# Per-batch loading of the transposed input in self-attention, and the issuing queue of the cross-attention constants

A Trainium2 kernel in raw Bass, reviewed for correctness before it was run.

## The reference

~~~python
import numpy as np
import jax
import jax.numpy as jnp
def _softmax(x, axis=-1):
    return jax.nn.softmax(x, axis=axis)
def _gelu(x):
    return jax.nn.gelu(x, approximate=True)
def _silu(x):
    return jax.nn.silu(x)
def _sigmoid(x):
    return jax.nn.sigmoid(x)
def _layernorm(x, axis=-1, eps=1e-05):
    m = jnp.mean(x, axis=axis, keepdims=True)
    v = jnp.var(x, axis=axis, keepdims=True)
    return (x - m) / jnp.sqrt(v + eps)
def _scatter_add(tgt, idx, src, axis=0):
    return tgt.at[idx].add(src)
def _segment_sum(src, seg, n):
    return jax.ops.segment_sum(src, seg, n)
kernel_name = 'mk_decoder_postln_d1_seqx_r4_a0d5a2'
def setup_inputs(seed: int=0):
    np.random.seed(seed)
    _w = jnp.asarray
    def _rec_inputs():
        import jax
        import jax.numpy as jnp
        _rk = jax.random.key(seed)
        x = 7.22e-05 + 1 * jax.random.normal(jax.random.fold_in(_rk, 1), (4, 512, 512), jnp.float32)
        _lenS = 512 - jax.random.randint(jax.random.fold_in(_rk, 7), (4,), 0, max(1, 512 // 4) + 1, jnp.int32)
        _lenS2 = 1024 - jax.random.randint(jax.random.fold_in(_rk, 8), (4,), 0, max(1, 1024 // 4) + 1, jnp.int32)
        _ctx_2048P = jax.random.normal(jax.random.fold_in(_rk, 11), (4, 16, 512), jnp.float32)
        _ctx_2048c = jax.random.dirichlet(jax.random.fold_in(_rk, 511), 0.3 * jnp.ones((16,), jnp.float32), (4, 1024))
        _ctx_2048t = jnp.einsum('bsk,bkd->bsd', _ctx_2048c, _ctx_2048P)
        _ctx_2048t = _ctx_2048t * jax.lax.rsqrt(jnp.mean(jnp.square(_ctx_2048t)) + 1e-12) * 0.953939
        ctx_2048 = 4.13588e-05 + 0.999923 * (_ctx_2048t + 0.3 * jax.random.normal(jax.random.fold_in(_rk, 611), (4, 1024, 512), jnp.float32))
        _validS = jnp.arange(512)[None, :] < _lenS[:, None]
        _validS2 = jnp.arange(1024)[None, :] < _lenS2[:, None]
        _causal = jnp.tril(jnp.ones((512, 512), dtype=bool))
        mask_BxS2_bf1 = jnp.ones((4, 1024), dtype=bool)
        return (x, ctx_2048, mask_BxS2_bf1)
    x, ctx_2048, mask_BxS2_bf1 = _rec_inputs()
    def _L0_attn_setup():
        import jax, jax.numpy as jnp
        import numpy as np
        H = 16
        key = jax.random.key(seed)
        ks = jax.random.split(key, 9)
        L, N, E, I = (512, 2, 512, 512)
        s = 0.02
        return {'query': jax.random.normal(ks[0], (L, N, E), jnp.float32), 'q_proj': jax.random.normal(ks[1], (I, E), jnp.float32) * s, 'q_bias': jax.random.normal(ks[2], (I,), jnp.float32) * s, 'k_proj': jax.random.normal(ks[3], (I, E), jnp.float32) * s, 'k_bias': jax.random.normal(ks[4], (I,), jnp.float32) * s, 'v_proj': jax.random.normal(ks[5], (I, E), jnp.float32) * s, 'v_bias': jax.random.normal(ks[6], (I,), jnp.float32) * s, 'out_proj': jax.random.normal(ks[7], (E, I), jnp.float32) * s, 'out_bias': jax.random.normal(ks[8], (E,), jnp.float32) * s}
    _L0_attn_all = _L0_attn_setup()
    _L0_attn_in = {k: v for k, v in _L0_attn_all.items() if k in ('q_proj', 'q_bias', 'k_proj', 'k_bias', 'v_proj', 'v_bias', 'out_proj', 'out_bias')}
    del _L0_attn_all
    def _L0_xattn_setup():
        import jax, jax.numpy as jnp
        import numpy as np
        import math
        D_MODEL = 512
        N_Q_HEADS = 16
        N_KV_HEADS = 4
        HEAD_DIM = D_MODEL // N_Q_HEADS
        B = 4
        S = 256
        def _alibi_slopes(num_heads):
            n = 2 ** int(math.floor(math.log2(num_heads)))
            m0 = 2.0 ** (-8.0 / n)
            return m0 ** jnp.arange(1, n + 1, dtype=jnp.float32)
        key = jax.random.key(seed)
        ks = jax.random.split(key, 8)
        xavier = lambda k, fi, fo: jax.random.normal(k, (fi, fo), jnp.float32) * math.sqrt(2.0 / (fi + fo))
        return {'query': jax.random.normal(ks[0], (B, S, D_MODEL), jnp.float32), 'key': jax.random.normal(ks[1], (B, S, D_MODEL), jnp.float32), 'value': jax.random.normal(ks[2], (B, S, D_MODEL), jnp.float32), 'mask': jnp.ones((B, S), dtype=bool), 'Wq': xavier(ks[3], D_MODEL, N_Q_HEADS * HEAD_DIM), 'Wk': xavier(ks[4], D_MODEL, N_KV_HEADS * HEAD_DIM), 'Wv': xavier(ks[5], D_MODEL, N_KV_HEADS * HEAD_DIM), 'Wo': xavier(ks[6], D_MODEL, D_MODEL)}
    _L0_xattn_all = _L0_xattn_setup()
    _L0_xattn_in = {k: v for k, v in _L0_xattn_all.items() if k in ('Wq', 'Wk', 'Wv', 'Wo')}
    del _L0_xattn_all
    def _L0_ffn_setup():
        import jax, jax.numpy as jnp
        import numpy as np
        ACT_BITS = 8
        EPS = 1e-05
        def act_quant(x, bits=ACT_BITS):
            qb = float(2 ** (bits - 1))
            scale = qb / jnp.clip(jnp.max(jnp.abs(x), axis=-1, keepdims=True), EPS)
            xq = jnp.clip(jnp.round(x * scale), -qb, qb - 1) / scale
            return x + jax.lax.stop_gradient(xq - x)
        def weight_quant(w):
            scale = 1.0 / jnp.clip(jnp.mean(jnp.abs(w)), EPS)
            wq = jnp.clip(jnp.round(w * scale), -1.0, 1.0) / scale
            return w + jax.lax.stop_gradient(wq - w)
        def fwht(x):
            shape = x.shape
            n = shape[-1]
            x = x.reshape(-1, n)
            h = 1
            while h < n:
                x = x.reshape(-1, n // (2 * h), 2, h)
                a, b = (x[..., 0, :], x[..., 1, :])
                x = jnp.stack([a + b, a - b], axis=-2).reshape(-1, n)
                h *= 2
            return (x * (1.0 / np.sqrt(n)).astype(np.float32)).reshape(shape)
        def bitlinear(x, w):
            return jnp.einsum('bsh,oh->bso', act_quant(x), weight_quant(w))
        def h_bitlinear(x, w):
            return jnp.einsum('bsh,oh->bso', act_quant(fwht(x)), weight_quant(w))
        key = jax.random.key(seed)
        k1, k2, k3, k4 = jax.random.split(key, 4)
        H, I = (512, 2048)
        B, S = (4, 512)
        std_in = 1.0 / np.sqrt(H)
        std_mid = 1.0 / np.sqrt(I)
        return {'x': jax.random.normal(k1, (B, S, H), dtype=jnp.float32), 'w_gate': jax.random.normal(k2, (I, H), dtype=jnp.float32) * std_in, 'w_up': jax.random.normal(k3, (I, H), dtype=jnp.float32) * std_in, 'w_down': jax.random.normal(k4, (H, I), dtype=jnp.float32) * std_mid}
    _L0_ffn_all = _L0_ffn_setup()
    _L0_ffn_in = {k: v for k, v in _L0_ffn_all.items() if k in ('w_gate', 'w_up', 'w_down')}
    del _L0_ffn_all
    return {'x': x, 'ctx_2048': ctx_2048, 'mask_BxS2_bf1': mask_BxS2_bf1, 'L0_attn_q_proj': _L0_attn_in['q_proj'], 'L0_attn_q_bias': _L0_attn_in['q_bias'], 'L0_attn_k_proj': _L0_attn_in['k_proj'], 'L0_attn_k_bias': _L0_attn_in['k_bias'], 'L0_attn_v_proj': _L0_attn_in['v_proj'], 'L0_attn_v_bias': _L0_attn_in['v_bias'], 'L0_attn_out_proj': _L0_attn_in['out_proj'], 'L0_attn_out_bias': _L0_attn_in['out_bias'], 'L0_xattn_Wq': _L0_xattn_in['Wq'], 'L0_xattn_Wk': _L0_xattn_in['Wk'], 'L0_xattn_Wv': _L0_xattn_in['Wv'], 'L0_xattn_Wo': _L0_xattn_in['Wo'], 'L0_ffn_w_gate': _L0_ffn_in['w_gate'], 'L0_ffn_w_up': _L0_ffn_in['w_up'], 'L0_ffn_w_down': _L0_ffn_in['w_down']}
def reference(x, ctx_2048, mask_BxS2_bf1, L0_attn_q_proj, L0_attn_q_bias, L0_attn_k_proj, L0_attn_k_bias, L0_attn_v_proj, L0_attn_v_bias, L0_attn_out_proj, L0_attn_out_bias, L0_xattn_Wq, L0_xattn_Wk, L0_xattn_Wv, L0_xattn_Wo, L0_ffn_w_gate, L0_ffn_w_up, L0_ffn_w_down):
    import jax
    import jax.numpy as jnp
    def _L0_attn_ref(query, q_proj, q_bias, k_proj, k_bias, v_proj, v_bias, out_proj, out_bias):
        import jax, jax.numpy as jnp
        import numpy as np
        H = 16
        L, N, E = query.shape
        h = H
        d = q_proj.shape[0] // h
        scale = d ** (-0.5)
        def split_heads(x):
            return x.reshape(L, N, h, d).transpose(1, 2, 0, 3)
        q = split_heads(query @ q_proj.T + q_bias) * scale
        k = split_heads(query @ k_proj.T + k_bias)
        v = split_heads(query @ v_proj.T + v_bias)
        scores = jnp.einsum('nhld,nhkd->nhlk', q, k)
        causal = jnp.tril(jnp.ones((L, L), dtype=bool))
        scores = jnp.where(causal, scores, jnp.float32(-10000.0))
        attn = jax.nn.softmax(scores, axis=-1)
        ctx = jnp.einsum('nhlk,nhkd->nhld', attn, v)
        ctx = ctx.transpose(2, 0, 1, 3).reshape(L, N, h * d)
        return ctx @ out_proj.T + out_bias
    def _L0_xattn_ref(query, key, value, mask, Wq, Wk, Wv, Wo):
        import jax, jax.numpy as jnp
        import numpy as np
        import math
        D_MODEL = 512
        N_Q_HEADS = 16
        N_KV_HEADS = 4
        HEAD_DIM = D_MODEL // N_Q_HEADS
        B = 4
        S = 256
        def _alibi_slopes(num_heads):
            n = 2 ** int(math.floor(math.log2(num_heads)))
            m0 = 2.0 ** (-8.0 / n)
            return m0 ** jnp.arange(1, n + 1, dtype=jnp.float32)
        b, q_len, d = query.shape
        kv_len = key.shape[1]
        G = N_KV_HEADS
        Hpg = N_Q_HEADS // G
        dh = HEAD_DIM
        Q = (query @ Wq).reshape(b, q_len, G, Hpg, dh)
        K = (key @ Wk).reshape(b, kv_len, G, dh)
        V = (value @ Wv).reshape(b, kv_len, G, dh)
        Q = Q / math.sqrt(dh)
        scores = jnp.einsum('bqghd,bkgd->bghqk', Q, K)
        rel = jnp.arange(kv_len, dtype=jnp.float32)[None, :] - jnp.arange(q_len, dtype=jnp.float32)[:, None]
        m = _alibi_slopes(N_Q_HEADS).reshape(1, G, Hpg, 1, 1)
        scores = scores + m * rel[None, None, None]
        neg = jnp.finfo(scores.dtype).min
        scores = jnp.where(mask[:, None, None, None, :], scores, neg)
        w = jax.nn.softmax(scores, axis=-1)
        out = jnp.einsum('bghqk,bkgd->bqghd', w, V)
        out = out.reshape(b, q_len, G * Hpg * dh)
        return out @ Wo
    def _L0_ffn_ref(x, w_gate, w_up, w_down):
        import jax, jax.numpy as jnp
        import numpy as np
        ACT_BITS = 8
        EPS = 1e-05
        def act_quant(x, bits=ACT_BITS):
            qb = float(2 ** (bits - 1))
            scale = qb / jnp.clip(jnp.max(jnp.abs(x), axis=-1, keepdims=True), EPS)
            xq = jnp.clip(jnp.round(x * scale), -qb, qb - 1) / scale
            return x + jax.lax.stop_gradient(xq - x)
        def weight_quant(w):
            scale = 1.0 / jnp.clip(jnp.mean(jnp.abs(w)), EPS)
            wq = jnp.clip(jnp.round(w * scale), -1.0, 1.0) / scale
            return w + jax.lax.stop_gradient(wq - w)
        def fwht(x):
            shape = x.shape
            n = shape[-1]
            x = x.reshape(-1, n)
            h = 1
            while h < n:
                x = x.reshape(-1, n // (2 * h), 2, h)
                a, b = (x[..., 0, :], x[..., 1, :])
                x = jnp.stack([a + b, a - b], axis=-2).reshape(-1, n)
                h *= 2
            return (x * (1.0 / np.sqrt(n)).astype(np.float32)).reshape(shape)
        def bitlinear(x, w):
            return jnp.einsum('bsh,oh->bso', act_quant(x), weight_quant(w))
        def h_bitlinear(x, w):
            return jnp.einsum('bsh,oh->bso', act_quant(fwht(x)), weight_quant(w))
        gate = bitlinear(x, w_gate)
        up = bitlinear(x, w_up)
        intermediate = jax.nn.silu(gate) * up
        return h_bitlinear(intermediate, w_down)
    x = _layernorm(x + _L0_attn_ref(x, L0_attn_q_proj, L0_attn_q_bias, L0_attn_k_proj, L0_attn_k_bias, L0_attn_v_proj, L0_attn_v_bias, L0_attn_out_proj, L0_attn_out_bias), axis=-1)
    x = _layernorm(x + _L0_xattn_ref(x, ctx_2048, ctx_2048, mask_BxS2_bf1, L0_xattn_Wq, L0_xattn_Wk, L0_xattn_Wv, L0_xattn_Wo), axis=-1)
    x = _layernorm(x + _L0_ffn_ref(x, L0_ffn_w_gate, L0_ffn_w_up, L0_ffn_w_down), axis=-1)
    return x
_drawn_inputs = setup_inputs
def setup_inputs(seed=0):
    import zlib
    import numpy as np
    out = dict(_drawn_inputs(seed))
    spreads = {}
    factors = {'L0_attn_q_proj': 3.892,
     'L0_attn_q_bias': 39.293,
     'L0_attn_k_proj': 3.911,
     'L0_attn_k_bias': 64.0,
     'L0_attn_v_bias': 6.883,
     'L0_attn_out_bias': 3.52}
    for name, (base, spread) in spreads.items():
        noise = np.random.default_rng([zlib.crc32(name.encode()), seed]).standard_normal(out[name].shape)
        drawn = base * np.exp(spread * noise) if base else spread * noise
        out[name] = jnp.asarray(drawn.astype(out[name].dtype))
    for name, factor in factors.items():
        out[name] = (out[name] * factor).astype(out[name].dtype)
    return out
~~~

## The kernel before

This version passed the check below.

Parts that the change does not touch are left out, as marked.

~~~python
import numpy as np
import concourse.bass as bass
from concourse import mybir
from contextlib import ExitStack
F32 = mybir.dt.float32
BF16 = mybir.dt.bfloat16
U8 = mybir.dt.uint8
ACT = mybir.ActivationFunctionType
ALU = mybir.AluOpType
AX = mybir.AxisListType
P = 128
B, S, D = 4, 512, 512
S2 = 1024
H, DH = 16, 32
G = 4
HPG = H // G
I = 2048
KT = D // P
NT = S // P
KVT = S2 // P
MI = I // P
EPS = 1e-5
SCALE = DH ** -0.5
MAGIC = 1.5 * 2.0 ** 23
MASKED = -2.0 ** 100
def self_attention(nc, A, x_sb, ahead):
    with ExitStack() as ctx:
        def sb(name, shape, dt=F32):
            return ctx.enter_context(nc.sbuf_tensor("a_" + name, shape, dt))
        def sem(name):
            return ctx.enter_context(nc.semaphore("a_" + name))
        w_qkv = sb("w_qkv", [P, KT, 3 * D])
        w_out = sb("w_out", [P, KT, D])
        b_qkv = sb("b_qkv", [P, 3 * D])
        b_out = sb("b_out", [P, D])
        ident = ahead["ident"]
        eps = sb("eps", [P, 1])
        xT = sb("xT", [P, KT, B, P])
        xn = sb("xn", [P, B, D])
        qkv = sb("qkv", [P, 3, B, D])
        prod = sb("prod", [P, B, D])
        score = sb("score", [P, B, H])
        e = sb("e", [P, B, H])
        prob = sb("prob", [P, B, H])
        smax = sb("smax", [P, H])
        den = sb("den", [P, H])
        rden = sb("rden", [P, H])
        cx = sb("cx", [P, B, D])
        cxT = sb("cxT", [P, B, KT, P])
        y = sb("y", [P, B, D])
        stats = sb("stats", [P, B, 6])
        mean = sb("mean", [P, B])
        dif = sb("dif", [P, B])
        sq = sb("sq", [P, B])
        var = sb("var", [P, B])
        std = sb("std", [P, B])
        rstd = sb("rstd", [P, B])
        ps_qkv = [ctx.enter_context(nc.psum_tensor(f"a_ps_qkv{n}", [P, D], F32)) for n in range(4)]
        ps_t = ctx.enter_context(nc.psum_tensor("a_ps_t", [P, D], F32))
        ps_o = [ctx.enter_context(nc.psum_tensor(f"a_ps_o{n}", [P, D], F32)) for n in range(2)]
        w_in = [sem(f"w_in{w}") for w in range(3)]
        w_out_in = sem("w_out_in")
        ahead_in = sem("ahead_in")
        consts_in = sem("consts_in")
        xT_in = sem("xT_in")
        xn_in = sem("xn_in")
        eps_set = sem("eps_set")
        qkv_done = sem("qkv_done")
        qkv_taken = sem("qkv_taken")
        score_ready = sem("score_ready")
        exp_done = sem("exp_done")
        ctx_ready = sem("ctx_ready")
        t_done = sem("t_done")
        t_taken = sem("t_taken")
        out_done = sem("out_done")
        out_taken = sem("out_taken")
        var_ready = sem("var_ready")
        std_done = sem("std_done")
        step = sem("step")
        ROWS = 11
        STEPS_ATT = 4 + 3 * (3 + 9)
        STEPS_LN = B * 4 + 1 + B
        NRING = len(ps_qkv)
        block = ctx.enter_context(nc.Block())
        @block.sync
        def _(sp):
            for w in range(3):
                columns = slice(w * D, (w + 1) * D)
                sp.dma_start(w_qkv[:, :, columns], A["w_qkv"].rearrange("(k p) n -> p k n", p=P)[:, :, columns]
                             ).then_inc(w_in[w], 16)
            sp.dma_start(w_out[:], A["w_out"].rearrange("(k p) n -> p k n", p=P)).then_inc(w_out_in, 16)
            sp.wait_ge(qkv_done, 3 * B)
            for name in ("wq", "wk", "wv", "wo"):
                sp.dma_start(ahead[name][:], A[name].rearrange("(k p) n -> p k n", p=P)).then_inc(ahead_in, 16)
            sp.dma_start(ahead["ctxT"][:], A["ctxT"][0:1].rearrange("o (k p) s -> p (o k) s", p=P)).then_inc(ahead_in, 16)
            with sp.Fori(0, NT - 1) as i:
                sp.wait_ge(qkv_done, 3 * B * i + 3 * B)
                sp.dma_start(xT[:], A["xT_t"][bass.ds(i + 1, 1)]
                             .rearrange("o (k p) b t -> p (o k) b t", p=P)).then_inc(xT_in, 16)
                sp.wait_ge(out_taken, B * i + B)
                sp.dma_start(xn[:], A["x_t"][bass.ds(i + 1, 1)].rearrange("o t b c -> t (o b) c")).then_inc(xn_in, 16)
            sp.wait_ge(ahead_in, 16 * 5)
        @block.gpsimd
        def _(pool):
            nc.gpsimd.memset(eps[:], EPS).then_inc(eps_set, 1)
        @block.scalar
        def _(act):
            act.dma_start(xT[:], A["xT_t"][0:1].rearrange("o (k p) b t -> p (o k) b t", p=P)).then_inc(xT_in, 16)
            act.dma_start(xn[:], A["x_t"][0:1].rearrange("o t b c -> t (o b) c")).then_inc(xn_in, 16)
            act.dma_start(b_qkv[:], A["b_qkv"].partition_broadcast(P)).then_inc(consts_in, 16)
            act.dma_start(b_out[:], A["b_out"].partition_broadcast(P)).then_inc(consts_in, 16)
            act.dma_start(ident[:], A["ident"]).then_inc(consts_in, 16)
            def exps(i, b):
                act.wait_ge(score_ready, (B - 1) * i + b)
                nc.scalar.activation(e[:, 0:b + 1, :], score[:, 0:b + 1, :], ACT.Exp, scale=SCALE).then_inc(exp_done, 1)
            def transposed(i):
                for b in range(B):
                    act.wait_ge(t_done, B * i + b + 1)
                    if not isinstance(i, int):
                        act.wait_ge(out_done, B * i)
                    nc.scalar.copy(cxT[:, b], ps_t[:].rearrange("p (k t) -> p k t", k=KT)).then_inc(t_taken, 1)
            def stds(i):
                if isinstance(i, int) and i == 0:
                    act.wait_ge(eps_set, 1)
                act.wait_ge(var_ready, i + 1)
                nc.scalar.activation(std[:], var[:], ACT.Sqrt, bias=eps[:, 0:1], scale=1.0 / D).then_inc(std_done, 1)
            act.wait_ge(eps_set, 1)
            for b in range(1, B):
                exps(0, b)
            transposed(0)
            exps(1, 1)
            stds(0)
            exps(1, 2)
            exps(1, 3)
            with act.Fori(2, NT) as i:
                transposed(i - 1)
                exps(i, 1)
                stds(i - 1)
                exps(i, 2)
                exps(i, 3)
            act.wait_ge(t_done, 0 + 1)
            for b in range(B):
                act.wait_ge(t_done, B * (NT - 1) + b + 1)
                act.wait_ge(out_done, B * (NT - 1))
                nc.scalar.copy(cxT[:, b], ps_t[:].rearrange("p (k t) -> p k t", k=KT)).then_inc(t_taken, 1)
            stds(NT - 1)
        @block.tensor
        def _(pe):
            def project(i, b, first=False):
                for w in range(3):
                    n = 3 * b + w
                    if not first or n >= NRING:
                        pe.wait_ge(qkv_taken, 3 * B * i + n - NRING + 1)
                    if first and b == 0:
                        pe.wait_ge(w_in[w], 16)
                    for k in range(KT):
                        last = nc.tensor.matmul(slot(i, n), xT[:, k, b, :], w_qkv[:, k, w * D:(w + 1) * D],
                                                start=k == 0, stop=k == KT - 1)
                    last.then_inc(qkv_done, 1)
            def slot(i, n):
                return ps_qkv[n % 4][:]
            def transpose(i):
                for b in range(B):
                    pe.wait_ge(ctx_ready, B * i + b + 1)
                    if b or not (isinstance(i, int) and i == 0):
                        pe.wait_ge(t_taken, B * i + b)
                    for k in range(KT):
                        last = nc.tensor.transpose(ps_t[:, k * P:(k + 1) * P], cx[:, b, k * P:(k + 1) * P], ident[:])
                    last.then_inc(t_done, 1)
            def output(i):
                for b in range(B):
                    pe.wait_ge(t_taken, B * i + b + 1)
                    if b >= 2 or not (isinstance(i, int) and i == 0):
                        pe.wait_ge(out_taken, B * i + b - 1)
                    for k in range(KT):
                        last = nc.tensor.matmul(ps_o[b % 2][:], cxT[:, b, k, :], w_out[:, k, :],
                                                start=k == 0, stop=k == KT - 1)
                    last.then_inc(out_done, 1)
            pe.wait_ge(xT_in, 16)
            for b in range(B):
                project(0, b, True)
            pe.wait_ge(consts_in, 48)
            pe.wait_ge(w_out_in, 16)
            pe.wait_ge(xT_in, 32)
            project(1, 0)
            transpose(0)
            project(1, 1)
            output(0)
            project(1, 2)
            project(1, 3)
            with pe.Fori(2, NT) as i:
                pe.wait_ge(xT_in, 16 * i + 16)
                project(i, 0)
                transpose(i - 1)
                project(i, 1)
                output(i - 1)
                project(i, 2)
                project(i, 3)
            transpose(NT - 1)
            output(NT - 1)
        @block.vector
        def _(dve):
            done = [0]
            start = [0]
            def link(ins):
                done[0] += 1
                ins.then_inc(step, 1)
                dve.wait_ge(step, start[0] + done[0])
            def count(ins, other):
                ins.then_inc(other, 1)
            def row(i, b, first=False):
                for w in range(3):
                    n = 3 * b + w
                    dve.wait_ge(qkv_done, 3 * B * i + n + 1)
                    nc.vector.tensor_tensor(qkv[:, w, b, :], ps_qkv[n % 4][:], b_qkv[:, w * D:(w + 1) * D],
                                            ALU.add).then_inc(qkv_taken, 1)
                dve.wait_ge(qkv_taken, 3 * B * i + 3 * b + 3)
                q, k, v = (qkv[:, w] for w in range(3))
                if not first:
                    dve.wait_ge(t_done, B * i)
                if b == 0:
                    nc.vector.tensor_copy(cx[:, 0, :], v[:, 0, :]).then_inc(ctx_ready, 1)
                    return
                n = b + 1
                pr = prod[:, 0:n, :]
                sc = score[:, 0:n, :]
                link(nc.vector.tensor_tensor(pr, k[:, 0:n, :], q[:, b:b + 1, :].broadcast_to([P, n, D]), ALU.mult))
                link(nc.vector.tensor_reduce(out=sc, in_=pr.rearrange("p n (h d) -> p n h d", d=DH), axis=AX.X,
# ... lines 229 to 245 left out
            def norm(i):
                dve.wait_ge(xn_in, 16 * i + 16)
                for b in range(B):
                    dve.wait_ge(out_done, B * i + b + 1)
                    nc.vector.tensor_tensor(y[:, b, :], ps_o[b % 2][:], xn[:, b, :], ALU.add).then_inc(out_taken, 1)
                    dve.wait_ge(out_taken, B * i + b + 1)
                    link(nc.vector.tensor_tensor(y[:, b, :], y[:, b, :], b_out[:], ALU.add))
                    link(nc.vector.bn_stats(stats[:, b, :], y[:, b, :]))
# ... lines 254 to 262 left out
                for b in range(B):
                    link(nc.vector.tensor_scalar(
                        x_sb[:, bass.ds(B * i + b, 1), :].rearrange("p o c -> p (o c)"), y[:, b, :],
                        mean[:, b:b + 1], rstd[:, b:b + 1], ALU.subtract, ALU.mult))
            dve.wait_ge(consts_in, 48)
            for b in range(B):
                row(0, b, True)
# ... lines 270 to 279 left out
            start0 = start[0] + per
            with dve.Fori(2, NT) as i:
                start[0] = start0 + (i - 2) * per
                done[0] = 0
# ... lines 284 to 287 left out
MASK_ROW = 9
# ... lines 289 to 314 left out
HALF_HEADS = H // 2
BPU = 2 * KVT
BLOCKS = G * BPU
MX = HALF_HEADS * NT * 2
MX_SPAN = 24
MX_FROM = (BLOCKS // 2 + 4, 5)
STD_SLOT = 8
RING = 4
SPLITS = [("K", 0), ("K", 1)] + [("Q", g) for g in range(G)]
FIRST = [("K", 0, 0), ("K", 1, 0)] + [("T", t, 0) for t in range(NT)] + [("Q", g, 0) for g in range(G)] \
    + [("V", c, 0) for c in range(2)]
CONSTS = 7
def cross_attention(nc, A, x_sb, ahead):
    with ExitStack() as ctx:
        def sb(name, shape, dt=F32):
            return ctx.enter_context(nc.sbuf_tensor("c_" + name, shape, dt))
        def sem(name):
            return ctx.enter_context(nc.semaphore("c_" + name))
        wq, wk, wv, wo, ident, ctxT = (ahead[name] for name in ("wq", "wk", "wv", "wo", "ident", "ctxT"))
        ident_b = sb("ident_b", [P, P], BF16)
        ones = sb("ones", [P, DH])
        eps = sb("eps", [P, 1])
        mask = sb("mask", [B, S2], U8)
        mask_b = sb("mask_b", [B, S2], BF16)
        mask_rows = nc.dram_tensor("mask_rows", [B, S2], BF16, kind="Internal").ap()
        xcur = sb("xcur", [P, NT, D])
        xT = sb("xT", [P, KT, S])
        y = xT
        full = sb("full", [P, 2, S])
        q_hi = sb("q_hi", [P, G, S], BF16)
# ... lines 345 to 350 left out
        v = sb("v", [P, KVT, P])
        q1 = sb("q1", [P, 2, HALF_HEADS, S], BF16)
        q2 = sb("q2", [P, 2, HALF_HEADS, S], BF16)
        k1 = sb("k1", [P, 2, 2, S2], BF16)
        k2 = sb("k2", [P, 2, 2, S2], BF16)
        probs = sb("probs", [P, RING, 2 * S])
        acc = sb("acc", [P, HPG, S])
# ... lines 358 to 371 left out
        ps_s = [ctx.enter_context(nc.psum_tensor(f"c_ps_s{n}", [P, 2 * S], F32)) for n in range(2)]
        ps_mx = [ctx.enter_context(nc.psum_tensor(f"c_ps_mx{n}", [P, S], F32)) for n in range(2)]
        ps_pv = ctx.enter_context(nc.psum_tensor("c_ps_pv", [P, S], F32))
        ps_job = ctx.enter_context(nc.psum_tensor("c_ps_job", [P, S], F32))
        consts_in = sem("consts_in")
        ctx_in = sem("ctx_in")
        q2_zeroed = sem("q2_zeroed")
# ... lines 379 to 402 left out
        ADDS = G * (KVT - 2) * 2
        TURNS = ("first", "middle", "last")
        SLOTS = {turn: cross_schedule(turn) for turn in TURNS}
        JOBS = {turn: job_numbers(SLOTS[turn]) for turn in TURNS}
        PRE = len(FIRST) + 1
# ... lines 408 to 414 left out
        def projected(b, kind, n):
            return FIRST.index((kind, n, 0)) if isinstance(b, int) and b == 0 else job(b - 1, (kind, n, 0))
        def summed_group(b, u):
            if u < G - 1:
                return job(b, ("den", u, "now"))
            return job(b, ("den", u, "end")) if turn_of(b) == "last" else job(b + 1, ("den", u, "before"))
        def block_of(n):
            return n // BPU, n % BPU // 2, n % 2
        def add_of(n):
            u, kt, p = block_of(n)
            return ((KVT - 2) * 2) * u + 2 * (max(kt, 1) - 1) + p + 1
        block = ctx.enter_context(nc.Block())
        @block.sync
        def _(sp):
            def load(b):
                sp.dma_start(ctxT[:], A["ctxT"][bass.ds(b, 1)].rearrange("o (k p) s -> p (o k) s", p=P)).then_inc(ctx_in, 16)
                src = x_sb[:].rearrange("p (t b) d -> p t b d", b=B)[:, :, bass.ds(b, 1), :].rearrange("p t o d -> p t (o d)")
                sp.dma_start(xcur[:], src).then_inc(ctx_in, 16)
            def stack(b, half):
                for q_dst, k_dst, q_parts, k_parts, done in ((q1, k1, (q_hi, q_hi, q_mid), (k_hi, k_mid, k_hi), stack1_in),
                                                             (q2, k2, (q_mid, q_hi, q_lo), (k_mid, k_lo, k_hi), stack2_in)):
                    for r in range(3):
                        rows = slice(32 * r, 32 * r + 32)
                        for j in range(HPG):
                            dst = q_dst[rows, half].rearrange("p (g j) s -> p g j s", j=HPG)[:, :, j, :]
                            sp.dma_start(dst, q_parts[r][32 * j:32 * j + 32, 2 * half:2 * half + 2, :]).then_inc(done[half], 16)
                        for g in range(2):
                            at = 32 * (2 * half + g)
                            sp.dma_start(k_dst[rows, half, g, :], k_parts[r][at:at + 32, :]).then_inc(done[half], 16)
                    if q_dst is q1:
                        for g in range(2):
                            sp.dma_start(k1[96 + MASK_ROW:97 + MASK_ROW, half, g, :],
                                         mask_rows[bass.ds(b, 1), :]).then_inc(done[half], 16)
            def send_max(b, half, last=False):
                for h in range(HALF_HEADS):
                    sp.dma_start(q2[96:99, half, h, :], mx_rows[3 * h:3 * h + 3, half, :]).then_inc(max_in[half], 16)
            sp.wait_ge(q2_zeroed, 1)
            sp.wait_ge(consts_in, 16 * CONSTS)
            sp.wait_ge(mask_ready, 1)
            sp.dma_start(mask_rows, mask_b[:]).then_inc(mask_stored, 16)
            sp.wait_ge(mask_stored, 16)
            sp.wait_ge(split_ready, 4)
            stack(0, 0)
            sp.wait_ge(job_taken, PRE)
            send_max(0, 0)
            def batch(b):
                later = not isinstance(b, int)
                last = turn_of(b) == "last"
                value = sp.snap if later else (lambda count: count)
                loads_used = value(projected(b, "V", 1) + 1)
                scores_before = value(BLOCKS * b)
                rows_1 = value(job(b, ("ext", 1, 0)) + 1)
                this = value(b)
                if not last:
                    following = value(b + 1)
                    parts_next = value(6 * b + 12)
                    scores_half = value(BLOCKS * b + BLOCKS // 2)
                    rows_0 = value(job(b, ("ext", 0, 0)) + 1)
                    sp.wait_ge(job_done, loads_used)
                    load(following)
                if later or b:
                    sp.wait_ge(s_done, scores_before)
                else:
                    sp.wait_ge(split_ready, 6)
                stack(this, 1)
                sp.wait_ge(job_taken, rows_1)
                send_max(this, 1)
                if not last:
                    sp.wait_ge(s_done, scores_half)
                    sp.wait_ge(split_ready, parts_next)
                    stack(following, 0)
                    sp.wait_ge(job_taken, rows_0)
                    send_max(following, 0)
            batch(0)
            with sp.Fori(1, B - 1) as b:
                batch(b)
            batch(B - 1)
        @block.gpsimd
        def _(pool):
            nc.gpsimd.memset(q2[96:128], 0.0).then_inc(q2_zeroed, 1)
            pool.wait_ge(q2_zeroed, 1)
            def batch(b):
                for n in range(BLOCKS):
                    u, kt, p = block_of(n)
                    if kt in (0, KVT - 1):
                        continue
                    pool.wait_ge(exp_done, BLOCKS * b + n + 1)
                    to = acc[:, 2 * p:2 * p + 2, :]
                    p_new = probs[:, n % RING, :].rearrange("p (h s) -> p h s", h=2)
                    if kt == 1:
                        if p == 0 and u:
                            pool.wait_ge(job_done, summed_group(b, u - 1) + 1)
                        elif p == 0 and turn_of(b) != "first":
                            pool.wait_ge(job_done, job(b, ("den", G - 1, "before")) + 1)
                        old = probs[:, (n - 2) % RING, :].rearrange("p (h s) -> p h s", h=2)
                    else:
                        pool.wait_ge(summed, ADDS * b + add_of(n) - 2)
                        old = to
                    nc.gpsimd.tensor_tensor(to, old, p_new, ALU.add).then_inc(summed, 1)
            batch(0)
            with pool.Fori(1, B - 1) as b:
                batch(b)
            batch(B - 1)
        @block.scalar
        def _(act):
            act.dma_start(ident_b[:], A["ident_b"]).then_inc(consts_in, 16)
            act.dma_start(mask[:], A["mask"]).then_inc(consts_in, 16)
            act.dma_start(q1[96:128].rearrange("p a h s -> p (a h) s"), A["q_ext"]).then_inc(consts_in, 16)
            for half in range(2):
                act.dma_start(k1[96:128, half], A["k1_ext"]).then_inc(consts_in, 16)
                act.dma_start(k2[96:128, half], A["k2_ext"]).then_inc(consts_in, 16)
            def take(kind, n, at, after_copy=None, after_norms=None):
                act.wait_ge(job_done, at + 1)
                if kind == "T":
                    if n == 0 and after_norms is not None:
                        act.wait_ge(x_ready, NT * after_norms)
                    nc.scalar.copy(xT[:, :, n * P:(n + 1) * P],
                                   ps_job[:].rearrange("p (k t) -> p k t", k=KT)).then_inc(job_taken, 1)
                elif kind == "V":
                    if after_copy is not None:
                        act.wait_ge(v_ready, after_copy)
                    nc.scalar.copy(v_next[:, 4 * n:4 * n + 4, :],
                                   ps_job[:].rearrange("p (k c) -> p k c", k=4)).then_inc(job_taken, 1)
                elif kind == "ext":
                    nc.scalar.copy(mx_rows[:, n, :], ps_job[:].bitcast(BF16)[0:3 * HALF_HEADS, 0:S]).then_inc(job_taken, 1)
            def take_parts(b, kind, n, at):
                act.wait_ge(job_done, at + 1)
                s = SPLITS.index((kind, n))
                if not (isinstance(b, int) and b == 0 and s < 2):
                    act.wait_ge(split_ready, 6 * b + s - 1)
                scale = SCALE if kind == "Q" else 1.0
                hi = q_hi[:, n, :] if kind == "Q" else k_hi[:, n * S:(n + 1) * S]
                if s == 0 and not (isinstance(b, int) and b == 0):
                    act.wait_ge(stack2_in[1], S2_IN * b)
                    act.wait_ge(stack1_in[1], S1_IN * b)
                nc.scalar.activation(full[:, s % 2, :], ps_job[:], ACT.Copy, scale=scale).then_inc(full_ready, 1)
                nc.scalar.activation(hi, ps_job[:], ACT.Copy, scale=scale).then_inc(job_taken, 1)
            def take_v(b):
                if not isinstance(b, int) or b:
                    act.wait_ge(job_taken, projected(b, "V", 1) + 1)
                nc.scalar.copy(v[:], v_next[:]).then_inc(v_ready, 1)
            def side(b, slot):
                for kind, n, m in SLOTS[turn_of(b)][slot]:
                    if kind in ("Q", "K"):
                        take_parts(b + 1, kind, n, job(b, (kind, n, m)))
                    elif kind in ("T", "V"):
                        take(kind, n, job(b, (kind, n, m)), b + 1,
# ... lines 562 to 614 left out
            batch(0)
            with act.Fori(1, B - 1) as b:
                batch(b)
            batch(B - 1)
        @block.tensor
        def _(pe):
            def do_job(b, kind, n, at):
# ... lines 622 to 630 left out
                elif kind == "Q":
                    for k in range(KT):
                        i = nc.tensor.matmul(ps_job[:], wq[:, k, n * P:(n + 1) * P], xT[:, k, :], start=k == 0, stop=k == KT - 1)
                elif kind == "K":
                    for k in range(KT):
# ... lines 636 to 642 left out
                elif kind == "ext":
                    pe.wait_ge(mx_split_ready, (2 * b + 1) if n == 0 else 2 * b + 2)
                    for t in range(NT):
                        i = nc.tensor.transpose(ps_job[:].bitcast(BF16)[0:3 * HALF_HEADS, t * P:(t + 1) * P],
                                                mx_split[:, t * HALF_HEADS:(t + 1) * HALF_HEADS, :]
                                                .rearrange("p h s -> p (h s)"), ident_b[:])
                elif kind == "den":
                    pe.wait_ge(summed, ADDS * b + (KVT - 2) * 2 * (n + 1))
# ... lines 651 to 662 left out
            def maxima(b, half, m):
# ... lines 664 to 667 left out
                if m >= 2 or not (isinstance(b, int) and b == 0 and half == 0):
                    pe.wait_ge(mx_taken, seq - 1)
                nc.tensor.matmul(ps_mx[m % 2][:], q1[:, half, h, t * P:(t + 1) * P], k1[:, half, h // HPG, c * S:(c + 1) * S],
                                 start=True, stop=True).then_inc(mx_done, 1)
            def some_maxima(b, slot, first, end):
# ... lines 673 to 692 left out
            def batch(b):
                for n in range(BLOCKS):
# ... lines 695 to 702 left out
                    for jj in range(2):
                        h = (u % 2) * HPG + 2 * p + jj
                        nc.tensor.matmul(ps_s[n % 2][:, jj * S:(jj + 1) * S], k1[:, half, u % 2, kt * P:(kt + 1) * P],
                                         q1[:, half, h, :], start=True, stop=False)
                        i = nc.tensor.matmul(ps_s[n % 2][:, jj * S:(jj + 1) * S], k2[:, half, u % 2, kt * P:(kt + 1) * P],
                                             q2[:, half, h, :], start=False, stop=True)
                        if jj:
# ... lines 710 to 720 left out
            for at, (kind, n, m) in enumerate(FIRST):
                do_job(0, kind, n, at)
            pe.wait_ge(consts_in, 16 * CONSTS)
            pe.wait_ge(small_set, 2)
            for m in range(MX):
                maxima(0, 0, m)
            do_job(0, "ext", 0, len(FIRST))
            batch(0)
            with pe.Fori(1, B - 1) as b:
                batch(b)
            batch(B - 1)
        @block.vector
        def _(dve):
# ... lines 734 to 773 left out
            def x_of(b, t):
                return x_sb[:, bass.ds(t * B + b, 1), :].rearrange("p o d -> p (o d)")
            def residual(b, t):
                at = job(b, ("out", t, "end")) if turn_of(b) == "last" else job(b + 1, ("out", t, "before"))
# ... lines 778 to 818 left out
            def batch(b):
                for n in range(BLOCKS + 1):
                    side(b, n)
            dve.wait_ge(consts_in, 16 * CONSTS)
            nc.vector.memset(eps[:], EPS).then_inc(small_set, 1)
            nc.vector.memset(ones[:], 1.0).then_inc(small_set, 1)
            nc.vector.tensor_scalar(mask_b[:], mask[:], -MASKED, MASKED, ALU.mult, ALU.add).then_inc(mask_ready, 1)
            for kind, n, m in FIRST:
                if kind in ("Q", "K"):
# ... lines 828 to 835 left out
            per = 6 + 2 * 6 + 2 * 4 + NT
            with dve.Fori(1, B - 1) as b:
                start[0] = first + (b - 1) * per
                done[0] = 0
# ... lines 840 to 844 left out
def quantize_weights(nc, A, w_sb, w_mean):
    with ExitStack() as ctx:
        def sb(name, shape, dt=F32):
            return ctx.enter_context(nc.sbuf_tensor("w_" + name, shape, dt))
        def sem(name):
            return ctx.enter_context(nc.semaphore("w_" + name))
        N = D * I // P
# ... lines 852 to 855 left out
        ps = ctx.enter_context(nc.psum_tensor("w_ps", [P, 512], F32))
# ... lines 857 to 901 left out
def feed_forward(nc, A, x_sb, w_sb, w_mean, out):
    with ExitStack() as ctx:
        def sb(name, shape, dt=F32):
            return ctx.enter_context(nc.sbuf_tensor("f_" + name, shape, dt))
        def sem(name):
            return ctx.enter_context(nc.semaphore("f_" + name))
        TILES = NT * B
        CH = I // D
        w_gate, w_up = (w_sb[m][:].rearrange("p (k n) -> p k n", k=KT) for m in range(2))
        w_down = w_sb[2][:].rearrange("p (m n) -> p m n", m=MI)
        ident = sb("ident", [P, P])
        ident_b = sb("ident_b", [P, P], BF16)
        had = sb("had", [P, P])
        magic = sb("magic", [P, 1])
# ... lines 916 to 951 left out
        ps_g = ctx.enter_context(nc.psum_tensor("f_ps_g", [P, D], F32))
        ps_u = ctx.enter_context(nc.psum_tensor("f_ps_u", [P, D], F32))
        ps_y = ctx.enter_context(nc.psum_tensor("f_ps_y", [P, I], F32))
        ps_job = [ctx.enter_context(nc.psum_tensor(f"f_ps_job{n}", [P, D], F32)) for n in range(2)]
        consts_in = sem("consts_in")
        small_set = sem("small_set")
        xq_ready = sem("xq_ready")
# ... lines 959 to 976 left out
        SMALL = 10
        block = ctx.enter_context(nc.Block())
        LAST_TURNS = 2
        def turns(engine, turn):
            turn(0)
            with engine.Fori(1, TILES // 2 - LAST_TURNS) as i:
                turn(i)
            for i in range(TILES // 2 - LAST_TURNS, TILES // 2):
                turn(i)
        FILL = 3
        BANK = {"mixed": (0, 1, 0, 1), "x": (0,), "y": (1, 0), "down": (1,)}
# ... lines 988 to 999 left out
        def _(sp):
            sp.dma_start(ident[:], A["ident"]).then_inc(consts_in, 16)
            sp.dma_start(ident_b[:], A["ident_b"]).then_inc(consts_in, 16)
            sp.dma_start(had[:], A["had"]).then_inc(consts_in, 16)
            with sp.Fori(0, NT) as t:
                for b in range(B):
                    p = b % 2
                    sp.wait_ge(res_ready, B * t + b + 1)
                    sp.dma_start(out[b].rearrange("(t p) d -> t p d", p=P)[bass.ds(t, 1)].rearrange("o p d -> p (o d)"),
                                 res[:, p, :]).then_inc(stored[p], 16)
            for p in range(2):
# ... lines 1011 to 1112 left out
        def _(pe):
# ... lines 1114 to 1125 left out
            def transpose_x(j, p, segment=None):
# ... lines 1127 to 1131 left out
                for k in range(KT):
                    i = nc.tensor.transpose(bank("x")[:].bitcast(BF16)[:, k * P:(k + 1) * P],
                                            xq[:, p, k * P:(k + 1) * P], ident_b[:])
                i.then_inc(job_done, 1)
            def project(j, p, at):
# ... lines 1137 to 1170 left out
            def down(j):
                pe.wait_ge(yq_ready, j + 1)
                for n in range(2):
                    bank_free(j, "y", n)
                    for k in range(MI // 2):
                        m = MI // 2 * n + k
                        i = nc.tensor.transpose(bank("y", n)[:].bitcast(BF16)[:, k * P:(k + 1) * P],
                                                yq[:, m * P:(m + 1) * P], ident_b[:])
                    i.then_inc(job_done, 1)
                bank_free(j, "down")
# ... lines 1181 to 1186 left out
            def turn(i):
                for p in range(2):
# ... lines 1189 to 1195 left out
                    down(j)
            pe.wait_ge(consts_in, 48)
            for j in range(2):
                transpose_x(j, j)
# ... lines 1200 to 1203 left out
        def _(dve):
# ... lines 1205 to 1209 left out
            def x_of(j):
                return x_sb[:, bass.ds(j, 1), :].rearrange("p o d -> p (o d)") if not isinstance(j, int) else x_sb[:, j, :]
            def quantize_x(j, p):
                c = slice(p, p + 1)
# ... lines 1214 to 1312 left out
            PER_TURN = 2 * (4 + 1 + 5)
            with dve.Fori(1, TILES // 2 - LAST_TURNS) as i:
                turn(i)
            assert done[0] == PER_TURN
# ... lines 1317 to 1320 left out
def build(nc, A, out):
    with ExitStack() as ctx:
        x_sb = ctx.enter_context(nc.sbuf_tensor("x_sb", [P, NT * B, D], F32))
        with ExitStack() as until_cross:
            ahead = {name: until_cross.enter_context(nc.sbuf_tensor(name, [P] + shape, F32)) for name, shape in
# ... lines 1326 to 1329 left out
        w_sb = [ctx.enter_context(nc.sbuf_tensor(f"w_{n}", [P, D * I // P], BF16)) for n in ("gate", "up", "down")]
        w_mean = ctx.enter_context(nc.sbuf_tensor("w_mean", [P, 3], F32))
        quantize_weights(nc, A, w_sb, w_mean)
        feed_forward(nc, A, x_sb, w_sb, w_mean, out)
def kernel(**inputs):
    import numpy as _np
    import concourse.bacc as _bacc
    from concourse import mybir as _mybir
    from concourse.bass_utils import run_bass_kernel_spmd as _run
    g = {k: _np.asarray(v) for k, v in inputs.items()}
    x = g["x"]
    arrays = {
        "xT_t": x.transpose(2, 0, 1).reshape(D, B, NT, P).transpose(2, 0, 1, 3),
        "x_t": x.reshape(B, NT, P, D).transpose(1, 2, 0, 3),
        "w_qkv": _np.concatenate([g[f"L0_attn_{n}_proj"].T for n in "qkv"], axis=1),
        "b_qkv": _np.concatenate([g[f"L0_attn_{n}_bias"] for n in "qkv"]),
# ... lines 1346 to 1354 left out
    slopes = ((2.0 ** (-8.0 / H)) ** _np.arange(1, H + 1)).astype(_np.float32)
    q_ext = _np.zeros((32, H, S), bf16)
    k1_ext = _np.zeros((32, 2, S2), bf16)
    k2_ext = _np.zeros((32, 2, S2), bf16)
    of_query = parts(-slopes[:, None] * _np.arange(S, dtype=_np.float32))
    for n, part in enumerate(parts(slopes)):
        q_ext[n] = q_ext[3 + n] = part[:, None]
        q_ext[6 + n] = of_query[n]
    keys = _np.arange(S2)
    k1_ext[0:3] = keys // 8 * 8
    k1_ext[3:6] = keys % 8
    k1_ext[6:9] = 1.0
    q_ext[MASK_ROW] = 1.0
    k2_ext[0:3] = 1.0
    had = _np.ones((1, 1), _np.float32)
    while len(had) < P:
        had = _np.block([[had, had], [had, -had]])
    arrays.update({
        "w_gate": g["L0_ffn_w_gate"].T, "w_up": g["L0_ffn_w_up"].T, "w_down": g["L0_ffn_w_down"].T, "had": had,
        "ctxT": g["ctx_2048"].transpose(0, 2, 1),
        "mask": g["mask_BxS2_bf1"].view(_np.uint8),
        "wq": g["L0_xattn_Wq"], "wk": g["L0_xattn_Wk"], "wv": g["L0_xattn_Wv"], "wo": g["L0_xattn_Wo"],
        "ident_b": _np.eye(P, dtype=bf16), "q_ext": q_ext, "k1_ext": k1_ext, "k2_ext": k2_ext,
    })
    nc = _bacc.Bacc("TRN2", target_bir_lowering=False, num_devices=1)
    maps, A = {}, {}
    for name, a in arrays.items():
        a = _np.ascontiguousarray(a)
        maps["in_" + name] = a
        A[name] = nc.dram_tensor("in_" + name, a.shape, _mybir.dt.from_np(a.dtype), kind="ExternalInput").ap()
    out = nc.dram_tensor("out_0", (B, S, D), F32, kind="ExternalOutput").ap()
# ... lines 1386 to 1389 left out
~~~

## The change

The transposed input tile of self-attention is loaded in four pieces, one per batch row, each with its own semaphore. A projection can then start when its own piece has landed, and a piece can be refilled as soon as the projection that read it is done, without waiting for the whole tile. The constants of cross-attention are issued from the sync queue, so that the scalar engine goes straight to its compute work.

~~~diff
--- before.py
+++ after.py
@@ -61,9 +61,9 @@
         w_in = [sem(f"w_in{w}") for w in range(3)]
         w_out_in = sem("w_out_in")
         ahead_in = sem("ahead_in")
         consts_in = sem("consts_in")
-        xT_in = sem("xT_in")
+        xT_in = [sem(f"xT_in{b}") for b in range(B)]
         xn_in = sem("xn_in")
         eps_set = sem("eps_set")
         qkv_done = sem("qkv_done")
         qkv_taken = sem("qkv_taken")
@@ -88,25 +88,32 @@
                 columns = slice(w * D, (w + 1) * D)
                 sp.dma_start(w_qkv[:, :, columns], A["w_qkv"].rearrange("(k p) n -> p k n", p=P)[:, :, columns]
                              ).then_inc(w_in[w], 16)
             sp.dma_start(w_out[:], A["w_out"].rearrange("(k p) n -> p k n", p=P)).then_inc(w_out_in, 16)
-            sp.wait_ge(qkv_done, 3 * B)
+            def load_xT(i):
+                for b in range(B):
+                    sp.wait_ge(qkv_done, 3 * B * (i - 1) + 3 * b + 3)
+                    sp.dma_start(xT[:, :, b, :], A["xT_t"][bass.ds(i, 1), :, b, :]
+                                 .rearrange("o (k p) t -> p (o k) t", p=P)).then_inc(xT_in[b], 16)
+            def load_xn(i):
+                sp.wait_ge(out_taken, B * i)
+                sp.dma_start(xn[:], A["x_t"][bass.ds(i, 1)].rearrange("o t b c -> t (o b) c")).then_inc(xn_in, 16)
+            load_xT(1)
             for name in ("wq", "wk", "wv", "wo"):
                 sp.dma_start(ahead[name][:], A[name].rearrange("(k p) n -> p k n", p=P)).then_inc(ahead_in, 16)
             sp.dma_start(ahead["ctxT"][:], A["ctxT"][0:1].rearrange("o (k p) s -> p (o k) s", p=P)).then_inc(ahead_in, 16)
-            with sp.Fori(0, NT - 1) as i:
-                sp.wait_ge(qkv_done, 3 * B * i + 3 * B)
-                sp.dma_start(xT[:], A["xT_t"][bass.ds(i + 1, 1)]
-                             .rearrange("o (k p) b t -> p (o k) b t", p=P)).then_inc(xT_in, 16)
-                sp.wait_ge(out_taken, B * i + B)
-                sp.dma_start(xn[:], A["x_t"][bass.ds(i + 1, 1)].rearrange("o t b c -> t (o b) c")).then_inc(xn_in, 16)
+            load_xn(1)
+            with sp.Fori(2, NT) as i:
+                load_xT(i)
+                load_xn(i)
             sp.wait_ge(ahead_in, 16 * 5)
         @block.gpsimd
         def _(pool):
             nc.gpsimd.memset(eps[:], EPS).then_inc(eps_set, 1)
         @block.scalar
         def _(act):
-            act.dma_start(xT[:], A["xT_t"][0:1].rearrange("o (k p) b t -> p (o k) b t", p=P)).then_inc(xT_in, 16)
+            for b in range(B):
+                act.dma_start(xT[:, :, b, :], A["xT_t"][0, :, b, :].rearrange("(k p) t -> p k t", p=P)).then_inc(xT_in[b], 16)
             act.dma_start(xn[:], A["x_t"][0:1].rearrange("o t b c -> t (o b) c")).then_inc(xn_in, 16)
             act.dma_start(b_qkv[:], A["b_qkv"].partition_broadcast(P)).then_inc(consts_in, 16)
             act.dma_start(b_out[:], A["b_out"].partition_broadcast(P)).then_inc(consts_in, 16)
             act.dma_start(ident[:], A["ident"]).then_inc(consts_in, 16)
@@ -146,8 +153,9 @@
             stds(NT - 1)
         @block.tensor
         def _(pe):
             def project(i, b, first=False):
+                pe.wait_ge(xT_in[b], 16 * i + 16)
                 for w in range(3):
                     n = 3 * b + w
                     if not first or n >= NRING:
                         pe.wait_ge(qkv_taken, 3 * B * i + n - NRING + 1)
@@ -175,22 +183,19 @@
                     for k in range(KT):
                         last = nc.tensor.matmul(ps_o[b % 2][:], cxT[:, b, k, :], w_out[:, k, :],
                                                 start=k == 0, stop=k == KT - 1)
                     last.then_inc(out_done, 1)
-            pe.wait_ge(xT_in, 16)
             for b in range(B):
                 project(0, b, True)
             pe.wait_ge(consts_in, 48)
             pe.wait_ge(w_out_in, 16)
-            pe.wait_ge(xT_in, 32)
             project(1, 0)
             transpose(0)
             project(1, 1)
             output(0)
             project(1, 2)
             project(1, 3)
             with pe.Fori(2, NT) as i:
-                pe.wait_ge(xT_in, 16 * i + 16)
                 project(i, 0)
                 transpose(i - 1)
                 project(i, 1)
                 output(i - 1)
@@ -447,8 +452,14 @@
                                          mask_rows[bass.ds(b, 1), :]).then_inc(done[half], 16)
             def send_max(b, half, last=False):
                 for h in range(HALF_HEADS):
                     sp.dma_start(q2[96:99, half, h, :], mx_rows[3 * h:3 * h + 3, half, :]).then_inc(max_in[half], 16)
+            sp.dma_start(ident_b[:], A["ident_b"]).then_inc(consts_in, 16)
+            sp.dma_start(mask[:], A["mask"]).then_inc(consts_in, 16)
+            sp.dma_start(q1[96:128].rearrange("p a h s -> p (a h) s"), A["q_ext"]).then_inc(consts_in, 16)
+            for half in range(2):
+                sp.dma_start(k1[96:128, half], A["k1_ext"]).then_inc(consts_in, 16)
+                sp.dma_start(k2[96:128, half], A["k2_ext"]).then_inc(consts_in, 16)
             sp.wait_ge(q2_zeroed, 1)
             sp.wait_ge(consts_in, 16 * CONSTS)
             sp.wait_ge(mask_ready, 1)
             sp.dma_start(mask_rows, mask_b[:]).then_inc(mask_stored, 16)
@@ -516,14 +527,8 @@
                 batch(b)
             batch(B - 1)
         @block.scalar
         def _(act):
-            act.dma_start(ident_b[:], A["ident_b"]).then_inc(consts_in, 16)
-            act.dma_start(mask[:], A["mask"]).then_inc(consts_in, 16)
-            act.dma_start(q1[96:128].rearrange("p a h s -> p (a h) s"), A["q_ext"]).then_inc(consts_in, 16)
-            for half in range(2):
-                act.dma_start(k1[96:128, half], A["k1_ext"]).then_inc(consts_in, 16)
-                act.dma_start(k2[96:128, half], A["k2_ext"]).then_inc(consts_in, 16)
             def take(kind, n, at, after_copy=None, after_norms=None):
                 act.wait_ge(job_done, at + 1)
                 if kind == "T":
                     if n == 0 and after_norms is not None:
~~~

## The check

The check is the build for the chip, then a run in the instruction-level simulator with its race detector on. The run must end, and the outputs must be finite and agree with the reference within bounds. The ways it can end:

A. it passes
B. a data race: two accesses to the same memory (SBUF, PSUM or DRAM) that nothing orders, a PSUM bank conflict among them
C. a semaphore race: a wait that different increments can meet, or an increment or clear that is not ordered with a wait and can change what the wait sees
D. deadlock or hang: instructions wait on each other for ever, whether the build finds the cycle, the simulator stops, or the run times out
E. NaN or inf turns up in an output or on the way
F. wrong values: finite, but they differ from the reference by more than the check allows
G. a read of memory that was never written or still holds another tile's data, or an access out of bounds
H. the build refuses the kernel: no space, an operand or instruction that the hardware rules do not allow, or a check of the builder such as low-precision accumulation
I. the chip stops the program with an error

## The review, before the run

**xT, write after read.** `xT` is `[P, KT, B, P]`. Its readers are the matmuls of `project(i, b)`, which touch only `xT[:, k, b, :]`. Its writers are four ACT loads for tile 0 and `load_xT(i)` on SP.

The refill is guarded by `sp.wait_ge(qkv_done, 3 * B * (i - 1) + 3 * b + 3)`. PE projects in the order (0,0)…(0,3), (1,0)…, with three increments each. For i=1, b=0 the bound is 3, the end of `project(0, 0)`. For i=3, b=3 it is 24+9+3=36, the end of `project(2, 3)`. The increment rides on the last matmul of each `w`, so all twelve matmuls of that row are finished.

**xT, read after write.** `pe.wait_ge(xT_in[b], 16 * i + 16)` stands at the head of `project`, so all 16 calls are covered. Each `xT_in[b]` gets 16 from ACT and three times 16 from SP, 64 in total. The last wait is 16·3+16=64.

Two loads on one semaphore are never in flight together. The SP load of tile i follows `project(i-1, b)`, which had itself waited for 16·i. No partial count can be mistaken for another load.

**Interleaved pieces.** A load of `xT[:, :, b, :]` is strided over `k`, while PE may be reading another `b` between its runs. The two touch disjoint bytes. The earlier version already had this pattern: the `w_qkv[:, :, columns]` loads have separate `w_in[w]`, and PE reads column block 0 while the others may still be arriving.

**SP order and deadlock.** `load_xT(1)` needs only projections of tile 0. These depend on ACT's first loads, the weights and DVE's `row(0, b, True)`.

`load_xn(1)` waits for `out_taken` 4, produced after `output(0)`. That comes after `project(1, 0)` and `project(1, 1)`, whose pieces were already issued.

In `Fori(2, NT)`, `load_xT(2)` waits for `qkv_done` 15…24 from tile 1. `load_xn(2)` waits for 8, reached after `output(1)`, which needs only loads already issued. Trip 3 repeats this. The sequence xT(1), xn(1), xT(2), xn(2), xT(3), xn(3) is the old one, so no old ordering through `out_taken` is lost. The `ahead` loads still follow `qkv_done` 12, the b=3 bound.

**xn.** Its bound was `B * i + B` before a load of tile i+1. It is now `B * i` before tile i, the same number. `xn_in` still ends at 64, matching `norm(3)`.

**Shapes.** `A["xT_t"]` is `[NT, D, B, P]`. `[bass.ds(i, 1), :, b, :]` gives `[1, D, P]`, rearranged to `[P, KT, P]`, the shape of `xT[:, :, b, :]`. ACT's `[0, :, b, :]` gives the same. Runs are 512 bytes, and four pieces cover all of `xT`, so nothing unwritten is read. `i - 1` on a loop value has precedent in `(i - 2) * per`.

**Cross-attention constants.** The loads are ident_b, mask, q1, two of k1 and two of k2: seven, equal to `CONSTS = 7`. All waiters use the full `16 * CONSTS`. SP issues them before its first wait, so it cannot block itself.

The mask row of `k1` and the stacks are still written after `sp.wait_ge(consts_in, 16 * CONSTS)`. `q1[96:128]` is disjoint from the stacked rows 0–95. Both SP and ACT use hardware descriptor generation, and these are plain copies.

**Reuse of SBUF across blocks.** The constants may land where self-attention tensors lay, and SP now writes there at once. `feed_forward` already begins with immediate SP loads after `quantize_weights`, so SP takes part in the boundary between blocks. SP's own earlier loads are all waited for, through `ahead_in` 80 and through PE and DVE.

**Numerics.** The arithmetic and accumulation order are unchanged.

The place that deserves the least trust is the early refill of one `xT` slice while PE reads its neighbours, together with the mixed dynamic and integer index in that load. The counts close the first, and ordinary indexing rules cover the second.

A 93%, B 2%, C 1%, D 1%, E 0.5%, F 0.5%, G 0.5%, H 1%, I 0.5%.

Forecast: A.

## The result

The version passed the check.

## Which parts matter

Each of these was run through the same check:

- the change without its part at lines 451 to 525 (from `sp.wait_ge(q2_zeroed, 1)`) of the kernel before: passed the check

## Why

The change passes because each finer piece of work kept its own guard, and because the order of the waits on SP stayed the same.

**Refill of `xT`.** Only PE reads `xT`, in `project(i, b)`, and only the columns of its own `b`. SP overwrites those columns after `sp.wait_ge(qkv_done, 3 * B * (i - 1) + 3 * b + 3)`. PE issues the rows in order and adds one to `qkv_done` after each of three `w` groups. The bound for i=1, b=0 is therefore 3, the end of `project(0, 0)`. The bound for i=3, b=3 is 36, the end of `project(2, 3)`. A bound of `3 * b` without the last 3 would have let the load overwrite a row that PE had yet to read or was reading.

**Arrival of `xT`.** The wait moved into `project` as `pe.wait_ge(xT_in[b], 16 * i + 16)`. It covers all 16 calls: four for tile 0, four for tile 1 and four in each of two trips. Each semaphore receives 16 from ACT and 48 from SP, and the last wait is 64. The load for tile i waits for a projection that itself waited for the previous load, so only one load is in flight per semaphore. One semaphore shared by four pieces would have mixed their partial counts. The Trainium skill's "DMA: Bandwidth & Descriptors" says that such a count can be filled by another transfer before the awaited one has landed.

**Order on SP.** `load_xT(i)` comes before `load_xn(i)`, as in the old loop. The reverse would have hung. SP would stand in `load_xn(1)` at `out_taken` 4, with `load_xT(1)` after it. PE would stand at `project(1, 0)`, waiting for `xT_in[0]` to reach 32, with `output(0)` after that. SP would need `output(0)`, and PE would need the load that SP had not issued.

**Load of `xn`.** `out_taken` at `B * i` before tile i is the old `B * i + B` before tile i+1, with the index shifted by one.

**Cross-attention constants.** Seven loads still meet `CONSTS = 7`. They write `ident_b`, `mask` and rows 96 to 127 of `q1`, `k1` and `k2`; `q2`, whose rows 96 to 127 Pool clears, is untouched. SP later writes the mask row inside `k1[96:128]`, and `sp.wait_ge(consts_in, 16 * CONSTS)` still orders that write after the constants. Sharing the SP queue would not have done so, since the same skill page says that two DMAs on one queue are not ordered in completion. Leaving the loads on ACT as well would have raised the count to 14 loads, so that the same waits could be met by a mixture.

**What the runs show.** The full version passed, and so did the version with the constants left as before. The `xT` part thus stands without the move of the constants. The move alone, and each slip described here, was not run. `norm` shows each increment of `out_taken`, but most of the lines in which DVE calls `norm` are left out, so that order rests on the passing runs. No time was shown, so whether either part gains speed is open.

## On a chip

By the code, each refill of `xT` is now four transfers with 512-byte runs in place of one with 2 KiB runs. The Trainium skill's "DMA: Bandwidth & Descriptors" gives a fixed cost of about 2 µs per DMA and 512 bytes as the smallest size for line rate. Whether the earlier start repays that on a chip is not run; nothing shown suggests a chip-only correctness fault.

## The review in hindsight

The forecast was right. The deciding step was the count of `qkv_done` against each refill, 3 for the first and 36 for the last, together with the remark that "Two loads on one semaphore are never in flight together". With the unchanged SP sequence, these close the race, the semaphore race and the deadlock for the `xT` part.

One step rested on precedent. The review judged the early SP writes into reused SBUF by how `feed_forward` begins, without a line showing how one block ends before the next begins. The version with the old issuing engine and the version with SP both passed, which agrees with the conclusion but does not show the mechanism. The review also did not say that the constants leave `q2` alone, although their loads now stand before `sp.wait_ge(q2_zeroed, 1)`. The destinations in the code show that they do.

## What to carry to other kernels

When one load is split into pieces that are in flight together and each is waited for by itself, give each piece its own semaphore and count two things for it: the last reader before its refill, and the arrival before its first use. Keep the order of blocking waits on the issuing queue, or redo the deadlock trace for a new order. When a load moves to another queue, keep the semaphore wait before any later write to the same bytes, because a shared queue does not order the completion of two DMAs.
